# A change to a kernel

A Trainium2 kernel in Tile for eight cores. Each change is traced through the code before it is run; then its result is given, and at the end why.

## The inputs

From the reference program:

~~~python
kernel_name = 'mk_seq_postln_d1_jaxref_r8_56b916'
_drawn_inputs = setup_float32
def setup_float32(seed: int=0):
    np.random.seed(seed)
    _w = jnp.asarray
    def _L0_attn_setup():
        import jax, jax.numpy as jnp
        import numpy as np
        D_MODEL = 256
        N_QUERY = 4
        N_HEAD = 8
        D_HEAD = D_MODEL // (N_QUERY * N_HEAD)
        D_KV = D_HEAD * N_HEAD
        BATCH, SEQ = (2, 256)
        key = jax.random.key(0)
        ks = jax.random.split(key, 5)
        w_scale = 1.0 / np.sqrt(D_MODEL).astype(np.float32)
        x = jax.random.normal(ks[0], (BATCH, SEQ, D_MODEL), jnp.float32)
        Wq = jax.random.normal(ks[1], (D_MODEL, D_MODEL), jnp.float32) * w_scale
        Wk = jax.random.normal(ks[2], (D_KV, D_MODEL), jnp.float32) * w_scale
        Wv = jax.random.normal(ks[3], (D_KV, D_MODEL), jnp.float32) * w_scale
        memory = jax.random.normal(ks[4], (D_KV, D_KV), jnp.float32) * 0.02
        memory_norm = jnp.ones((D_KV, 1), jnp.float32)
        memory_weight = jnp.ones((1,), jnp.float32)
        return dict(x=x, Wq=Wq, Wk=Wk, Wv=Wv, memory=memory, memory_norm=memory_norm, memory_weight=memory_weight)
    _L0_attn_in = _L0_attn_setup()
    def _L0_ffn_setup():
        import jax, jax.numpy as jnp
        import numpy as np
        D_MODEL = 256
        D_EXPERT = 1024
        EPS = 1e-08
        def ternary_quant(w):
            scale = jnp.mean(jnp.abs(w)) + EPS
            q = jnp.clip(jnp.round(w / scale), -1.0, 1.0) * scale
            return w + jax.lax.stop_gradient(q - w)
        key = jax.random.key(0)
        k_x, k_up, k_gate, k_down = jax.random.split(key, 4)
        std_in = 1.0 / np.sqrt(D_MODEL)
        std_exp = 1.0 / np.sqrt(D_EXPERT)
        return {'x': jax.random.normal(k_x, (4, 256, D_MODEL), dtype=jnp.float32), 'W_up': jax.random.normal(k_up, (D_EXPERT, D_MODEL), dtype=jnp.float32) * std_in, 'W_gate': jax.random.normal(k_gate, (D_EXPERT, D_MODEL), dtype=jnp.float32) * std_in, 'W_down': jax.random.normal(k_down, (D_MODEL, D_EXPERT), dtype=jnp.float32) * std_exp}
    _L0_ffn_in = _L0_ffn_setup()
    _d = {'L0_attn_x': _L0_attn_in['x'], 'L0_attn_Wq': _L0_attn_in['Wq'], 'L0_attn_Wk': _L0_attn_in['Wk'], 'L0_attn_Wv': _L0_attn_in['Wv'], 'L0_attn_memory': _L0_attn_in['memory'], 'L0_attn_memory_norm': _L0_attn_in['memory_norm'], 'L0_attn_memory_weight': _L0_attn_in['memory_weight'], 'L0_ffn_W_up': _L0_ffn_in['W_up'], 'L0_ffn_W_gate': _L0_ffn_in['W_gate'], 'L0_ffn_W_down': _L0_ffn_in['W_down']}
    _x0 = _d['L0_attn_x']
    _d['L0_attn_x'] = jax.random.normal(jax.random.fold_in(jax.random.key(0), 1), (2, 1024, 256), dtype=_x0.dtype)
    del _x0
    return _d
def setup_float32(seed=0):
    import zlib
    import numpy as np
    out = dict(_drawn_inputs(seed))
    spreads = {'L0_attn_memory_norm': (1.0, 0.2)}
    factors = {}
    for name, (base, spread) in spreads.items():
        noise = np.random.default_rng([zlib.crc32(name.encode()), seed]).standard_normal(out[name].shape)
        drawn = base * np.exp(spread * noise) if base else spread * noise
        out[name] = jnp.asarray(drawn.astype(out[name].dtype))
    for name, factor in factors.items():
        out[name] = (out[name] * factor).astype(out[name].dtype)
    return out
def setup_inputs():
    return {k: jnp.asarray(v).astype(jnp.bfloat16) for k, v in setup_float32(0).items()}
~~~

## The kernel

This version passes the check below.

~~~python
import concourse.bass as bass
import concourse.tile as tile
from concourse import mybir
from concourse.libnrt import (
    PhysicalAddress,
    get_dma_mask_from_physical,
    logical_to_physical_core_id,
)
from concourse.masks import make_identity
FP32 = mybir.dt.float32
BF16 = mybir.dt.bfloat16
I32 = mybir.dt.int32
ALU = mybir.AluOpType
AF = mybir.ActivationFunctionType
AX = mybir.AxisListType
ENG = mybir.EngineType
NH, NQ, DH, D, T, E = 8, 4, 8, 256, 1024, 1024
SCALE = float(DH) ** -0.5
def input_shard_spec():
    return {"L0_attn_x": ("core_a", None, None)}
def compute(nc, tc, ins, ytiles, cp, wp, ppool, ps_s, ps_o, ps_m):
    x = ins["L0_attn_x"]
    wq, wk, wv = ins["L0_attn_Wq"], ins["L0_attn_Wk"], ins["L0_attn_Wv"]
    mem, mnorm, mweight = ins["L0_attn_memory"], ins["L0_attn_memory_norm"], ins["L0_attn_memory_weight"]
    wup, wgate, wdown = ins["L0_ffn_W_up"], ins["L0_ffn_W_gate"], ins["L0_ffn_W_down"]
    V, S, P, G, SP = nc.vector, nc.scalar, nc.tensor, nc.gpsimd, nc.sync
    xs = cp.tile([128, 4, 2, D], BF16, name="xs")
    wqs = cp.tile([128, 2, D], BF16, name="wqs")
    wks = cp.tile([64, D], BF16, name="wks")
    wvs = cp.tile([64, D], BF16, name="wvs")
    mem2b = cp.tile([128, 2, 65], BF16, name="mem2b")
    mw = cp.tile([128, 1], BF16, name="mw")
    ident = cp.tile([128, 128], BF16, name="ident")
    wqp = cp.tile([128, 2, NQ, 2, 128], BF16, name="wqp")
    wkp = cp.tile([128, 2, 2, 128], BF16, name="wkp")
    va = cp.tile([128, 8, NH, DH + 1], BF16, name="va")
    ones = cp.tile([128, 128], FP32, name="ones")
    wut = cp.tile([128, 2, E], BF16, name="wut")
    wgt = cp.tile([128, 2, E], BF16, name="wgt")
    wdt = cp.tile([128, 8, D], BF16, name="wdt")
    S.dma_start(out=wqs[:], in_=wq[:, :].rearrange("(o p) d -> p o d", p=128))
    S.dma_start(out=wks[:], in_=wk[:, :])
    S.preload_act_table(AF.Exp)
    V.memset(wqp[:].bitcast(I32), 0)
    make_identity(nc, ident[:])
    G.memset(wkp[:], 0.0)
    G.dma_start(out=wvs[:], in_=wv[:, :])
    G.memset(va[:, :, :, DH : DH + 1], 1.0)
    G.memset(ones[:], 1.0)
    G.dma_start(out=mw[:], in_=mweight[None, :].to_broadcast([128, 1]))
    mem2 = cp.tile([128, 2, 65], FP32, name="mem2")
    G.memset(mem2b[:], 0.0)
    for o in range(2):
        G.dma_start(out=mem2b[o * 64 : o * 64 + 64, o, 0:64], in_=mem[:, :])
        G.dma_start(out=mem2b[o * 64 : o * 64 + 64, o, 64:65], in_=mnorm[:, :])
    G.tensor_copy(mem2[:], mem2b[:])
    j = SP.partition_id() & 3
    for c in range(4):
        off = ((j + c) & 3) * 256
        SP.dma_start(
            out=xs[:, c, :, :],
            in_=x[0, bass.ds(off, 256), :].rearrange("(t p) d -> p t d", p=128),
        )
    SP.dma_start_transpose(out=wut[:], in_=wup[:, :])
    SP.dma_start_transpose(out=wgt[:], in_=wgate[:, :])
    SP.dma_start_transpose(out=wdt[:], in_=wdown[:, :])
    wvt = cp.tile([128, 2, 64], BF16, name="wvt")
    xt = cp.tile([128, 8, 2, 128], BF16, name="xt")
    kp = cp.tile([128, 2, T], BF16, name="kp")
    qp = cp.tile([128, 2, 2, NQ, 128], BF16, name="qp")
    h0 = ps_s.tile([128, 1536], FP32, name="h0", tag="s")
    h1 = ps_s.tile([128, 1536], FP32, name="h1", tag="s")
    ho = ps_o.tile([128, 512], FP32, name="ho", tag="o")
    hs = (h0, h1)
    wqT = [h[:, 0:128].bitcast(BF16) for h in hs]
    xT = [h[:, 512:640].bitcast(BF16).rearrange("p (dh t) -> p dh t", dh=2) for h in hs]
    q0 = [h[:, 1024:1280] for h in hs]
    k0 = h0[:, 128:384]
    wkT = ho[:, 0:64].bitcast(BF16).rearrange("p (dh q) -> p dh q", dh=2)
    for dh in range(2):
        for o in range(2):
            P.transpose(
                wqT[dh][:, o * 128 : (o + 1) * 128], wqs[:, o, dh * 128 : (dh + 1) * 128], ident[:]
            )
    wqp_v = wqp[:].rearrange("p dh q g (r i) -> p dh (q g r) i", r=4)
    V.tensor_copy(wqp_v[:, 0, :, 0:8], wqT[0].rearrange("p (n i) -> p n i", i=8))
    S.copy(wqp_v[:, 1, :, 0:8], wqT[1].rearrange("p (n i) -> p n i", i=8))
    wqc = cp.tile([128, 2, D], BF16, name="wqc")
    G.tensor_copy(wqc[:].rearrange("p dh (n i) -> p dh n i", i=8), wqp_v[:, :, :, 0:8])
    for dh in range(2):
        P.transpose(wkT[:, dh, :], wks[:, dh * 128 : (dh + 1) * 128], ident[0:64, 0:64])
    V.tensor_copy(
        wkp[:].rearrange("p dh g (r i) -> p (dh g r) i", r=4)[:, :, 0:8],
        wkT.rearrange("p dh (n i) -> p (dh n) i", i=8),
    )
    def x_transpose(dst, c, t):
        for dh in range(2):
            P.transpose(dst[:, dh, :], xs[:, c, t, dh * 128 : (dh + 1) * 128], ident[:])
    def k_proj(dst, g, lo, n):
        for dh in range(2):
            P.matmul(
                dst.rearrange("p (t s) -> p t s", t=n),
                wkp[:, dh, g, :],
                xt[:, lo : lo + n, dh, :],
                start=dh == 0,
                stop=dh == 1,
            )
    def q_proj(dst, g, b, qs=range(NQ)):
        for k, q in enumerate(qs):
            for dh in range(2):
                P.matmul(
                    dst[:, k * 128 : (k + 1) * 128],
                    wqp[:, dh, q, g, :],
                    xt[:, b, dh, :],
                    start=dh == 0,
                    stop=dh == 1,
                )
    def v_proj(dst, c):
        for t in range(2):
            for dh in range(2):
                P.matmul(
                    dst[:, t * 64 : (t + 1) * 64],
                    xt[:, c * 2 + t, dh, :],
                    wvt[:, dh, :],
                    start=dh == 0,
                    stop=dh == 1,
                )
    def v_evac(src, c):
        V.tensor_copy(
            va[:, 2 * c : 2 * c + 2, :, 0:8], src.rearrange("p (t h i) -> p t h i", t=2, h=NH)
        )
    x_transpose(xT[0], 0, 0)
    x_transpose(xT[1], 0, 1)
    S.copy(xt[:, 0], xT[0])
    V.tensor_copy(xt[:, 1], xT[1])
    k_proj(k0[:, 0:128], 0, 0, 1)
    q_proj(q0[0], 0, 0, (0, 1))
    V.tensor_copy(kp[:, 0, 0:128], k0[:, 0:128])
    q_proj(q0[1], 0, 0, (2, 3))
    k_proj(k0[:, 128:256], 0, 1, 1)
    S.copy(qp[:, 0, 0, 0:2, :], q0[0].rearrange("p (q s) -> p q s", q=2))
    V.tensor_copy(qp[:, 0, 0, 2:4, :], q0[1].rearrange("p (q s) -> p q s", q=2))
    V.tensor_copy(kp[:, 0, 128:256], k0[:, 128:256])
    order = [
        (t, h) for c in range(4) for g in range(2) for t in (2 * c, 2 * c + 1) for h in range(4 * g, 4 * g + 4)
    ]
    units = [(0, t, h) for t, h in order] + [(1, t, h) for t in range(8) for h in range(NH)]
    groups = [units[u : u + 3] for u in range(0, len(units), 3)]
    NG = len(groups)
    sc, pts, ops = {}, {}, {}
    def scores(i):
        sc[i] = ps_s.tile([128, 1536], FP32, name="sps", tag="s")
        for k, (b, t, h) in enumerate(groups[i]):
            g, r = h // 4, h % 4
            P.matmul(
                sc[i][:, k * 512 : (k + 1) * 512],
                kp[32 * r : 32 * r + 32, g, t * 128 : (t + 1) * 128],
                qp[32 * r : 32 * r + 32, g, b, :, :],
                start=True,
                stop=True,
            )
    def expo(i):
        n = len(groups[i]) * 512
        pts[i] = ppool.tile([128, 1536], BF16, name="pt")
        S.activation(pts[i][:, 0:n], sc[i][:, 0:n], AF.Exp, scale=SCALE)
    def pv(i):
        for k, (b, t, h) in enumerate(groups[i]):
            first = b not in ops
            if first:
                ops[b] = ps_o.tile([128, 512], FP32, name="ops", tag="o")
            for q in range(NQ):
                o = (q * NH + h) * (DH + 1)
                P.matmul(
                    ops[b][:, o : o + DH + 1],
                    pts[i][:, k * 512 + q * 128 : k * 512 + (q + 1) * 128],
                    va[:, t, h, :],
                    start=first and q == 0,
                    stop=t == 7,
                    skip_group_check=True,
                )
    scores(0)
    m = ps_m.tile([128, 512], FP32, name="m", tag="m")
    k_proj(m[:, 0:256], 1, 0, 2)
    V.tensor_copy(kp[:, 1, 0:256], m[:, 0:256])
    scores(1)
    for n, pool in ((0, ps_o), (1, ps_m)):
        q1 = pool.tile([128, 512], FP32, name="q1", tag="o" if n == 0 else "m")
        q_proj(q1, 1, 0, (2 * n, 2 * n + 1))
        V.tensor_copy(
            qp[:, 1, 0, 2 * n : 2 * n + 2, :], q1[:, 0:256].rearrange("p (q s) -> p q s", q=2)
        )
    def values0():
        mm = ps_m.tile([128, 512], FP32, name="m", tag="m")
        wvT = mm[:, 384:448].bitcast(BF16).rearrange("p (dh q) -> p dh q", dh=2)
        for dh in range(2):
            P.transpose(wvT[:, dh, :], wvs[:, dh * 128 : (dh + 1) * 128], ident[0:64, 0:64])
        V.tensor_copy(wvt[:], wvT)
        v_proj(mm[:, 256:384], 0)
        v_evac(mm[:, 256:384], 0)
    slots = {i: [] for i in range(NG)}
    def xchunk(c, vc):
        mm = ps_m.tile([128, 512], FP32, name="m", tag="m")
        if c is not None:
            xTc = mm[:, 0:256].bitcast(BF16).rearrange("p (t dh s) -> p t dh s", t=2, dh=2)
            for t in range(2):
                x_transpose(xTc[:, t], c, t)
            V.tensor_copy(xt[:, 2 * c : 2 * c + 2], xTc)
        if vc is not None:
            v_proj(mm[:, 256:384], vc)
            v_evac(mm[:, 256:384], vc)
    def kchunk(c, g):
        mm = ps_m.tile([128, 512], FP32, name="m", tag="m")
        k_proj(mm[:, 0:256], g, 2 * c, 2)
        V.tensor_copy(kp[:, g, c * 256 : (c + 1) * 256], mm[:, 0:256])
    for s0, c, vc in ((0, 1, None), (4, 2, 1), (8, 3, 2), (11, None, 3)):
        slots[s0].append(lambda c=c, vc=vc: xchunk(c, vc))
        if c is not None:
            slots[s0 + 1].append(lambda c=c: kchunk(c, 0))
            slots[s0 + 2].append(lambda c=c: kchunk(c, 1))
    def qb(g):
        mm = ps_m.tile([128, 512], FP32, name="m", tag="m")
        q_proj(mm, g, 1)
        V.tensor_copy(qp[:, g, 1, :, :], mm[:].rearrange("p (q s) -> p q s", q=NQ))
    slots[15].append(lambda: qb(0))
    slots[17].append(lambda: qb(1))
    sg = cp.tile([128, 2, 256], FP32, name="sg")
    qe = cp.tile([128, 2, 256], FP32, name="qe")
    base = cp.tile([128, 2, D], FP32, name="base")
    wmix = cp.tile([128, 1], FP32, name="wmix")
    wcmp = cp.tile([128, 1], FP32, name="wcmp")
    held = {}
    def qc():
        mm = ps_m.tile([128, 512], FP32, name="m", tag="m")
        held["qc"] = mm
        for o in range(2):
            for dh in range(2):
                P.matmul(
                    mm[:, o * 256 : (o + 1) * 256].rearrange("p (t s) -> p t s", t=2),
                    wqc[:, dh, o * 128 : (o + 1) * 128],
                    xt[:, 0:2, dh, :],
                    start=dh == 0,
                    stop=dh == 1,
                )
    def elu():
        mm = held["qc"][:].rearrange("p (o s) -> p o s", o=2)
        th = cp.tile([128, 1], FP32, name="th")
        S.activation(th[:], mw[:], AF.Tanh, scale=0.5)
        S.activation(qe[:], mm, AF.Exp)
        V.tensor_scalar(wmix[:], th[:], 0.5, 0.5, ALU.mult, ALU.add)
        V.tensor_scalar(wcmp[:], th[:], -0.5, 0.5, ALU.mult, ALU.add)
        V.tensor_scalar(qe[:], qe[:], 1.0, -1.0, ALU.min, ALU.add)
        V.scalar_tensor_tensor(sg[:], mm, 0.0, qe[:], ALU.max, ALU.add)
    def amem(b):
        mm = ps_m.tile([128, 512], FP32, name="m", tag="m")
        av = mm[:, 0:260].rearrange("p (q f) -> p q f", q=NQ)
        for o in range(2):
            P.matmul(
                mm[:, o * 130 : (o + 1) * 130],
                sg[:, o, b * 128 : (b + 1) * 128],
                mem2[:].rearrange("p o f -> p (o f)"),
                start=True,
                stop=True,
            )
        rd = wp.tile([128, NQ], FP32, name="rd")
        V.reciprocal(rd[:], av[:, :, 64])
        V.tensor_scalar(rd[:], rd[:], wmix[:], None, ALU.mult)
        bv = base[:, b, :].rearrange("p (q f) -> p q f", q=NQ)
        V.tensor_tensor(bv, av[:, :, 0:64], rd[:].unsqueeze(2).to_broadcast([128, NQ, 64]), ALU.mult)
        V.tensor_tensor(base[:, b, :], base[:, b, :], xs[:, 0, b, :], ALU.add)
    slots[12].append(qc)
    slots[14].append(elu)
    slots[18].append(lambda: amem(0))
    slots[20].append(lambda: amem(1))
    red = cp.tile([128, 12], FP32, name="red")
    scl = cp.tile([128, 3], FP32, name="scl")
    thr = cp.tile([128, 3], FP32, name="thr")
    nthr = cp.tile([128, 3], FP32, name="nthr")
    hsu = cp.tile([128, 1], FP32, name="hsu")
    call = cp.tile([128, 1], FP32, name="call")
    wts = (wut, wgt, wdt)
    tu = cp.tile([128, 2, E], BF16, name="tu")
    tg = cp.tile([128, 2, E], BF16, name="tg")
    td = cp.tile([128, 8, D], BF16, name="td")
    terns = (tu, tg, td)
    def flat(t):
        return t[:].rearrange("p a b -> p (a b)")
    def abs_piece(k, i):
        V.tensor_reduce(
            red[:, k * 4 + i : k * 4 + i + 1],
            flat(wts[k])[:, i * 512 : (i + 1) * 512],
            AX.X,
            ALU.add,
            apply_absolute_value=True,
        )
    for n in range(12):
        slots[3 + n].append(lambda n=n: abs_piece(n // 4, n % 4))
    def scales():
        mm = ps_m.tile([128, 512], FP32, name="m", tag="m")
        P.matmul(mm[:, 0:12], ones[:], red[:], start=True, stop=True)
        V.tensor_reduce(scl[:], mm[:, 0:12].rearrange("p (k i) -> p k i", k=3), AX.X, ALU.add)
        V.tensor_scalar(scl[:], scl[:], 1.0 / (D * E), 1e-8, ALU.mult, ALU.add)
        V.tensor_scalar(thr[:], scl[:], 0.5, None, ALU.mult)
        V.tensor_scalar(nthr[:], scl[:], -0.5, None, ALU.mult)
        V.tensor_copy(hsu[:], thr[:, 0:1])
        V.tensor_tensor(call[:], scl[:, 1:2], scl[:, 2:3], ALU.mult)
        V.tensor_tensor(call[:], call[:], hsu[:], ALU.mult)
    def ternary(k, i):
        w = flat(wts[k])[:, i * 1024 : (i + 1) * 1024]
        o = flat(terns[k])[:, i * 1024 : (i + 1) * 1024]
        neg = wp.tile([128, 1024], BF16, name="neg")
        G.tensor_scalar(neg[:], w, nthr[:, k : k + 1], None, ALU.is_lt)
        G.tensor_scalar(o, w, thr[:, k : k + 1], None, ALU.is_gt)
        G.tensor_tensor(o, o, neg[:], ALU.subtract)
    slots[16].append(scales)
    for s0, k, i in ((17, 0, 0), (18, 0, 1), (19, 1, 0), (20, 1, 1), (23, 2, 0), (24, 2, 1)):
        slots[s0].append(lambda k=k, i=i: ternary(k, i))
    def layernorm(dsts, src, tag):
        st = wp.tile([128, 6], FP32, name="st" + tag)
        ag = wp.tile([128, 2], FP32, name="ag" + tag)
        v = wp.tile([128, 1], FP32, name="v" + tag)
        w = wp.tile([128, 1], FP32, name="w" + tag)
        y0 = wp.tile([128, 1], FP32, name="ya" + tag)
        y1 = wp.tile([128, 1], FP32, name="yb" + tag)
        y2 = wp.tile([128, 1], FP32, name="yc" + tag)
        a0 = wp.tile([128, 1], FP32, name="aa" + tag)
        a1 = wp.tile([128, 1], FP32, name="ab" + tag)
        V.bn_stats(st[:], src)
        V.bn_aggr(ag[:], st[:])
        V.tensor_scalar(v[:], ag[:, 1:2], 1e-5, None, ALU.add)
        V.tensor_scalar(
            y0[:].bitcast(I32), v[:].bitcast(I32), -0.5, float(0x5F3759DF), ALU.mult, ALU.add
        )
        V.tensor_scalar(w[:], v[:], 0.0625, None, ALU.mult)
        V.scalar_tensor_tensor(a0[:], y0[:], v[:], y0[:], ALU.mult, ALU.mult)
        V.scalar_tensor_tensor(y1[:], a0[:], -3.0, y0[:], ALU.add, ALU.mult)
        V.scalar_tensor_tensor(a1[:], y1[:], w[:], y1[:], ALU.mult, ALU.mult)
        V.scalar_tensor_tensor(y2[:], a1[:], -0.75, y1[:], ALU.add, ALU.mult)
        for d in dsts:
            V.tensor_scalar(d, src, ag[:, 0:1], y2[:], ALU.subtract, ALU.mult)
    class Tail:
        def __init__(self, b):
            self.b = b
            self.t = {}
            self.dps = None
        def norm1(self):
            rec = wp.tile([128, NQ * NH], FP32, name="rec")
            ov = ops[self.b][:, 0:288].rearrange("p (n e) -> p n e", e=DH + 1)
            V.reciprocal(rec[:], ov[:, :, DH])
            xr = wp.tile([128, D], FP32, name="xr")
            V.scalar_tensor_tensor(
                xr[:].rearrange("p (n i) -> p n i", i=DH),
                ov[:, :, 0:DH],
                wcmp[:],
                rec[:].unsqueeze(2).to_broadcast([128, NQ * NH, DH]),
                ALU.mult,
                ALU.mult,
            )
            V.tensor_tensor(xr[:], xr[:], base[:, self.b, :], ALU.add)
            self.x1 = wp.tile([128, D], FP32, name="x1")
            self.x1b = wp.tile([128, D], BF16, name="x1b")
            layernorm([self.x1b[:], self.x1[:]], xr[:], "a")
        def trans(self):
            tps = ps_m.tile([128, 512], FP32, name="m", tag="m")
            tv = tps[:, 0:128].bitcast(BF16)
            for dh in range(2):
                P.transpose(
                    tv[:, dh * 128 : (dh + 1) * 128], self.x1b[:, dh * 128 : (dh + 1) * 128], ident[:]
                )
            self.x1t = wp.tile([128, 2, 128], BF16, name="x1t")
            V.tensor_copy(self.x1t[:], tv.rearrange("p (a s) -> p a s", a=2))
            self.hid = wp.tile([128, 8, 128], BF16, name="hid")
            return tps
        def up(self, e0, n, u=None, g=None):
            if u is None:
                f = ps_m.tile([128, 512], FP32, name="m", tag="m")
                u, g = f[:, 0 : n * 128], f[:, 256 : 256 + n * 128]
            for dst, w in ((u, tu), (g, tg)):
                for k in range(n):
                    for dh in range(2):
                        P.matmul(
                            dst[:, k * 128 : (k + 1) * 128],
                            w[:, dh, (e0 + k) * 128 : (e0 + k + 1) * 128],
                            self.x1t[:, dh, :],
                            start=dh == 0,
                            stop=dh == 1,
                        )
            self.t[e0] = (n, u, g)
        def act(self, e0):
            n, u, g = self.t[e0]
            t = wp.tile([128, 512], FP32, name="t")
            tv = t[:, 0 : n * 128]
            S.activation(tv, u, AF.Tanh, scale=hsu[:])
            V.scalar_tensor_tensor(tv, tv, 1.0, u, ALU.add, ALU.mult)
            V.tensor_tensor(
                self.hid[:, e0 : e0 + n, :].rearrange("p a s -> p (a s)"), tv, g, ALU.mult
            )
        def down(self, ks):
            if 0 in ks and self.dps is None:
                self.dps = ps_m.tile([128, 512], FP32, name="m", tag="m")
            for k in ks:
                P.matmul(
                    self.dps[:, 0:256], self.hid[:, k, :], td[:, k, :], start=k == 0, stop=k == 7
                )
        def norm2(self):
            z = wp.tile([128, D], FP32, name="z")
            V.scalar_tensor_tensor(
                z[:], self.dps[:, 0:256], call[:], self.x1[:], ALU.mult, ALU.add
            )
            layernorm([ytiles[self.b][:]], z[:], "b")
    ta, tb = Tail(0), Tail(1)
    def warm(n):
        mm = ps_m.tile([128, 512], FP32, name="m", tag="m")
        for _ in range(n):
            P.matmul(mm[:], tu[:, 0, 0:128], tu[:, 0, 0:512], start=True, stop=True)
    for i in (40, 41, 42):
        slots[i].append(lambda: warm(2))
    slots[21].append(ta.norm1)
    slots[25].append(ta.trans)
    for n in range(4):
        slots[26 + 2 * n].append(lambda n=n: ta.up(2 * n, 2))
        slots[28 + 2 * n].insert(0, lambda n=n: ta.act(2 * n))
    slots[36].append(lambda: ta.down(range(0, 4)))
    slots[37].append(lambda: ta.down(range(4, 8)))
    slots[37].append(ta.norm2)
    yield
    for i in range(NG):
        expo(i)
        if i + 2 < NG:
            scores(i + 2)
        if i == 0:
            values0()
        pv(i)
        for f in slots[i]:
            f()
    tb.norm1()
    warm(9)
    fm = tb.trans()
    f0 = ps_s.tile([128, 1536], FP32, name="sps", tag="s")
    f1 = ps_s.tile([128, 1536], FP32, name="sps", tag="s")
    fo = ps_o.tile([128, 512], FP32, name="fo", tag="o")
    banks = [f0[:, 0:256], f0[:, 512:768], f0[:, 1024:1280]]
    banks += [f1[:, 0:256], f1[:, 512:768], f1[:, 1024:1280], fo[:, 0:256], fm[:, 256:512]]
    tb.dps = f0[:, 0:512]
    for n in range(4):
        tb.up(2 * n, 2, banks[2 * n], banks[2 * n + 1])
        tb.act(2 * n)
        if n > 0:
            tb.down((2 * n - 2, 2 * n - 1))
    tb.down((6, 7))
    tb.norm2()
def kernel(tc, ins, outs):
    nc = tc.nc
    out = outs[0]
    with (
        tc.tile_pool(name="const", bufs=1) as cp,
        tc.tile_pool(name="work", bufs=2) as wp,
        tc.tile_pool(name="pp", bufs=3) as ppool,
        tc.tile_pool(name="ps_s", bufs=2, space=bass.MemoryType.PSUM) as ps_s,
        tc.tile_pool(name="ps_o", bufs=1, space=bass.MemoryType.PSUM) as ps_o,
        tc.tile_pool(name="ps_m", bufs=1, space=bass.MemoryType.PSUM) as ps_m,
    ):
        recv = cp.tile([128, 2, 8, D], BF16, name="recv")
        ytiles = [cp.tile([128, D], BF16, name="y%d" % b) for b in range(2)]
        out_v = out[:, :, :].flatten_outer_dims().rearrange("(r b p) d -> p b r d", b=2, p=128)
        with (
            tc.manual_schedule(engines={ENG.PE, ENG.Activation, ENG.DVE, ENG.Pool, ENG.SP}),
        ):
            stages = compute(nc, tc, ins, ytiles, cp, wp, ppool, ps_s, ps_o, ps_m)
            next(stages)
            with tc.collective(replica_groups=[list(range(8))], shared_outs=[recv[:]], sems=2) as cc:
                for _ in stages:
                    pass
                gather(nc, tc, cc, out_v, recv, ytiles)
def gather(nc, tc, cc, out_v, recv, ytiles):
    for arm in tc.SwitchCoreId([ENG.Pool, ENG.SP, ENG.Activation]):
        node = arm.pa.node_id
        rank = arm.logical % 8
        root = logical_to_physical_core_id(arm.logical - rank, node, trn_type="TRN2")
        if rank == 0:
            cc.wait_entry_barrier(synchronizes=[recv[:]])
            for b in range(2):
                nc.scalar.dma_start(out=out_v[:, b, 0, :], in_=ytiles[b][:])
            for b in range(2):
                total = 0
                for rr in range(1, 8):
                    src = logical_to_physical_core_id(arm.logical + rr, node, trn_type="TRN2")
                    total += bin(get_dma_mask_from_physical(src, root)).count("1")
                cc.wait_inc(cc.sems[b], total, acquire=[recv[:, b]])
                nc.sync.dma_start(out=out_v[:, b, 1:8, :], in_=recv[:, b, 1:8, :])
        else:
            me = arm.pa.phys
            pa = PhysicalAddress.from_phys(root, node_id=node)
            for b in range(2):
                cc.remote_dma(
                    recv[:, b, rank, :],
                    ytiles[b][:],
                    remote_sem=cc.sems[b],
                    pid=pa.pnc,
                    routing_id=pa.rid,
                    dma_engine_mask=get_dma_mask_from_physical(me, root),
                )
~~~

## The check

Each version is built for the chip and then run in the instruction-level simulator with its race detector on. The run must end, and the outputs must be finite and agree with the reference within bounds. A version can fail by a data race, a semaphore race, a deadlock, NaN or inf, wrong values, a read of memory that it has not written, or a refusal by the build. The simulator fills memory that was never written with NaN and refuses most reads of bytes that still belong to an earlier tile. Tile gives a tile its slot at its first write; tiles of one tag take their slots in the order in which the code first writes them, while other ready work may be reordered; a deadlock over slots is found when the kernel is built.

## Change 1, to the kernel above

~~~diff
--- before.py
+++ after.py
@@ -189,40 +189,48 @@
         V.tensor_copy(
             qp[:, 1, 0, 2 * n : 2 * n + 2, :], q1[:, 0:256].rearrange("p (q s) -> p q s", q=2)
         )
-    def values0():
-        mm = ps_m.tile([128, 512], FP32, name="m", tag="m")
+    slots = {i: [] for i in range(NG)}
+    def xchunk(c, vc, wv_too=False):
+        mm = ps_m.tile([128, 512], FP32, name="m", tag="m")
+        xTc = mm[:, 0:256].bitcast(BF16).rearrange("p (t dh s) -> p t dh s", t=2, dh=2)
         wvT = mm[:, 384:448].bitcast(BF16).rearrange("p (dh q) -> p dh q", dh=2)
-        for dh in range(2):
-            P.transpose(wvT[:, dh, :], wvs[:, dh * 128 : (dh + 1) * 128], ident[0:64, 0:64])
-        V.tensor_copy(wvt[:], wvT)
-        v_proj(mm[:, 256:384], 0)
-        v_evac(mm[:, 256:384], 0)
-    slots = {i: [] for i in range(NG)}
-    def xchunk(c, vc):
-        mm = ps_m.tile([128, 512], FP32, name="m", tag="m")
+        if vc is not None:
+            v_proj(mm[:, 256:384], vc)
+        if wv_too:
+            for dh in range(2):
+                P.transpose(wvT[:, dh, :], wvs[:, dh * 128 : (dh + 1) * 128], ident[0:64, 0:64])
         if c is not None:
-            xTc = mm[:, 0:256].bitcast(BF16).rearrange("p (t dh s) -> p t dh s", t=2, dh=2)
             for t in range(2):
                 x_transpose(xTc[:, t], c, t)
             V.tensor_copy(xt[:, 2 * c : 2 * c + 2], xTc)
+        if wv_too:
+            V.tensor_copy(wvt[:], wvT)
+        if vc is not None:
+            v_evac(mm[:, 256:384], vc)
+    def kchunk(c, g, vc=None):
+        mm = ps_m.tile([128, 512], FP32, name="m", tag="m")
         if vc is not None:
             v_proj(mm[:, 256:384], vc)
+        k_proj(mm[:, 0:256], g, 2 * c, 2)
+        if vc is not None:
             v_evac(mm[:, 256:384], vc)
-    def kchunk(c, g):
-        mm = ps_m.tile([128, 512], FP32, name="m", tag="m")
-        k_proj(mm[:, 0:256], g, 2 * c, 2)
         V.tensor_copy(kp[:, g, c * 256 : (c + 1) * 256], mm[:, 0:256])
-    for s0, c, vc in ((0, 1, None), (4, 2, 1), (8, 3, 2), (11, None, 3)):
-        slots[s0].append(lambda c=c, vc=vc: xchunk(c, vc))
-        if c is not None:
-            slots[s0 + 1].append(lambda c=c: kchunk(c, 0))
-            slots[s0 + 2].append(lambda c=c: kchunk(c, 1))
+    slots[0].append(lambda: xchunk(1, None, True))
+    slots[1].append(lambda: kchunk(1, 0, 0))
+    slots[2].append(lambda: kchunk(1, 1))
+    slots[4].append(lambda: xchunk(2, 1))
+    slots[5].append(lambda: kchunk(2, 0))
+    slots[6].append(lambda: kchunk(2, 1))
+    slots[8].append(lambda: xchunk(3, 2))
+    slots[9].append(lambda: kchunk(3, 0))
+    slots[10].append(lambda: kchunk(3, 1))
+    slots[11].append(lambda: xchunk(None, 3))
     def qb(g):
         mm = ps_m.tile([128, 512], FP32, name="m", tag="m")
         q_proj(mm, g, 1)
         V.tensor_copy(qp[:, g, 1, :, :], mm[:].rearrange("p (q s) -> p q s", q=NQ))
-    slots[15].append(lambda: qb(0))
-    slots[17].append(lambda: qb(1))
+    slots[3].append(lambda: qb(0))
+    slots[7].append(lambda: qb(1))
     sg = cp.tile([128, 2, 256], FP32, name="sg")
     qe = cp.tile([128, 2, 256], FP32, name="qe")
     base = cp.tile([128, 2, D], FP32, name="base")
@@ -267,10 +275,10 @@
         bv = base[:, b, :].rearrange("p (q f) -> p q f", q=NQ)
         V.tensor_tensor(bv, av[:, :, 0:64], rd[:].unsqueeze(2).to_broadcast([128, NQ, 64]), ALU.mult)
         V.tensor_tensor(base[:, b, :], base[:, b, :], xs[:, 0, b, :], ALU.add)
-    slots[12].append(qc)
-    slots[14].append(elu)
-    slots[18].append(lambda: amem(0))
-    slots[20].append(lambda: amem(1))
+    slots[13].append(qc)
+    slots[15].append(elu)
+    slots[17].append(lambda: amem(0))
+    slots[19].append(lambda: amem(1))
     red = cp.tile([128, 12], FP32, name="red")
     scl = cp.tile([128, 3], FP32, name="scl")
     thr = cp.tile([128, 3], FP32, name="thr")
@@ -293,7 +301,7 @@
             apply_absolute_value=True,
         )
     for n in range(12):
-        slots[3 + n].append(lambda n=n: abs_piece(n // 4, n % 4))
+        slots[n].append(lambda n=n: abs_piece(n // 4, n % 4))
     def scales():
         mm = ps_m.tile([128, 512], FP32, name="m", tag="m")
         P.matmul(mm[:, 0:12], ones[:], red[:], start=True, stop=True)
@@ -305,14 +313,18 @@
         V.tensor_tensor(call[:], scl[:, 1:2], scl[:, 2:3], ALU.mult)
         V.tensor_tensor(call[:], call[:], hsu[:], ALU.mult)
     def ternary(k, i):
-        w = flat(wts[k])[:, i * 1024 : (i + 1) * 1024]
-        o = flat(terns[k])[:, i * 1024 : (i + 1) * 1024]
+        n = wts[k].shape[1] if k < 2 else 4
+        if k < 2:
+            w, o = wts[k][:, :, i * 512 : (i + 1) * 512], terns[k][:, :, i * 512 : (i + 1) * 512]
+        else:
+            w, o = wts[k][:, i * 4 : (i + 1) * 4, :], terns[k][:, i * 4 : (i + 1) * 4, :]
         neg = wp.tile([128, 1024], BF16, name="neg")
-        G.tensor_scalar(neg[:], w, nthr[:, k : k + 1], None, ALU.is_lt)
-        G.tensor_scalar(o, w, thr[:, k : k + 1], None, ALU.is_gt)
-        G.tensor_tensor(o, o, neg[:], ALU.subtract)
-    slots[16].append(scales)
-    for s0, k, i in ((17, 0, 0), (18, 0, 1), (19, 1, 0), (20, 1, 1), (23, 2, 0), (24, 2, 1)):
+        nv = neg[:].rearrange("p (a b) -> p a b", a=n)
+        V.tensor_scalar(nv, w, nthr[:, k : k + 1], None, ALU.is_lt)
+        V.tensor_scalar(o, w, thr[:, k : k + 1], None, ALU.is_gt)
+        V.tensor_tensor(o, o, nv, ALU.subtract)
+    slots[12].append(scales)
+    for s0, k, i in ((13, 0, 0), (14, 1, 0), (16, 0, 1), (18, 1, 1), (24, 2, 0), (27, 2, 1)):
         slots[s0].append(lambda k=k, i=i: ternary(k, i))
     def layernorm(dsts, src, tag):
         st = wp.tile([128, 6], FP32, name="st" + tag)
@@ -384,9 +396,10 @@
                             start=dh == 0,
                             stop=dh == 1,
                         )
-            self.t[e0] = (n, u, g)
-        def act(self, e0):
-            n, u, g = self.t[e0]
+            for k in range(0, n, 2):
+                self.t[e0 + k] = (u[:, k * 128 : (k + 2) * 128], g[:, k * 128 : (k + 2) * 128])
+        def act(self, e0, n=2):
+            u, g = self.t[e0]
             t = wp.tile([128, 512], FP32, name="t")
             tv = t[:, 0 : n * 128]
             S.activation(tv, u, AF.Tanh, scale=hsu[:])
@@ -412,41 +425,40 @@
         mm = ps_m.tile([128, 512], FP32, name="m", tag="m")
         for _ in range(n):
             P.matmul(mm[:], tu[:, 0, 0:128], tu[:, 0, 0:512], start=True, stop=True)
-    for i in (40, 41, 42):
-        slots[i].append(lambda: warm(2))
-    slots[21].append(ta.norm1)
-    slots[25].append(ta.trans)
+    slots[26].append(ta.trans)
     for n in range(4):
-        slots[26 + 2 * n].append(lambda n=n: ta.up(2 * n, 2))
-        slots[28 + 2 * n].insert(0, lambda n=n: ta.act(2 * n))
-    slots[36].append(lambda: ta.down(range(0, 4)))
-    slots[37].append(lambda: ta.down(range(4, 8)))
-    slots[37].append(ta.norm2)
+        slots[27 + 2 * n].append(lambda n=n: ta.up(2 * n, 2))
+        slots[29 + 2 * n].insert(0, lambda n=n: ta.act(2 * n))
+    slots[37].append(lambda: ta.down(range(0, 4)))
+    slots[38].append(lambda: ta.down(range(4, 8)))
+    slots[38].append(ta.norm2)
+    slots[40].append(lambda: warm(2))
+    slots[41].append(lambda: warm(1))
     yield
     for i in range(NG):
         expo(i)
         if i + 2 < NG:
             scores(i + 2)
-        if i == 0:
-            values0()
-        pv(i)
         for f in slots[i]:
             f()
+        if 0 < i <= NG - 3:
+            pv(i - 1)
+        if i >= NG - 3:
+            pv(i)
+        if i == 22:
+            ta.norm1()
     tb.norm1()
-    warm(9)
-    fm = tb.trans()
+    warm(8)
+    tb.trans()
     f0 = ps_s.tile([128, 1536], FP32, name="sps", tag="s")
     f1 = ps_s.tile([128, 1536], FP32, name="sps", tag="s")
-    fo = ps_o.tile([128, 512], FP32, name="fo", tag="o")
-    banks = [f0[:, 0:256], f0[:, 512:768], f0[:, 1024:1280]]
-    banks += [f1[:, 0:256], f1[:, 512:768], f1[:, 1024:1280], fo[:, 0:256], fm[:, 256:512]]
-    tb.dps = f0[:, 0:512]
-    for n in range(4):
-        tb.up(2 * n, 2, banks[2 * n], banks[2 * n + 1])
-        tb.act(2 * n)
-        if n > 0:
-            tb.down((2 * n - 2, 2 * n - 1))
-    tb.down((6, 7))
+    tb.dps = ps_o.tile([128, 512], FP32, name="fo", tag="o")
+    tb.up(0, 2, f0[:, 0:256], f0[:, 512:768])
+    tb.up(2, 2, f0[:, 1024:1280], f1[:, 0:256])
+    tb.up(4, 4, f1[:, 512:1024], f1[:, 1024:1536])
+    for e0 in range(0, 8, 2):
+        tb.act(e0, 2)
+        tb.down((e0, e0 + 1))
     tb.norm2()
 def kernel(tc, ins, outs):
     nc = tc.nc
@@ -454,7 +466,7 @@
     with (
         tc.tile_pool(name="const", bufs=1) as cp,
         tc.tile_pool(name="work", bufs=2) as wp,
-        tc.tile_pool(name="pp", bufs=3) as ppool,
+        tc.tile_pool(name="pp", bufs=4) as ppool,
         tc.tile_pool(name="ps_s", bufs=2, space=bass.MemoryType.PSUM) as ps_s,
         tc.tile_pool(name="ps_o", bufs=1, space=bass.MemoryType.PSUM) as ps_o,
         tc.tile_pool(name="ps_m", bufs=1, space=bass.MemoryType.PSUM) as ps_m,
~~~

### Trace

1. The diff, in order.
- `values0` is removed. `xchunk` gains `wv_too`; its order becomes v_proj, wv transposes, x transposes, then evacuations (tag "m", one bank).
- `kchunk` gains `vc`, using columns 256:384 of its own "m" tile.
- qb moves to slots 3 and 7; qc/elu/amem move to 13/15/17/19; abs pieces move to slots 0..11; scales moves to 12.
- `ternary` goes from Pool to DVE with 3-D views, at slots 13, 14, 16, 18, 24, 27.
- `up` files pairs in `self.t`; `act` takes `n=2`.
- Tail-0 slots move by one, and the warm calls change.
- The loop runs `pv(i - 1)` after the slots, and `ta.norm1` moves to i == 22.
- The final tail uses f0 and f1, plus a "o" tile for `dps`.
- `pp` goes from 3 to 4 buffers.

2. Is every `pv` run exactly once? There are 128 units in groups of 3, so NG = 43. At i=0, `0 < i` is false and nothing runs. i=1 runs pv(0), and i=20 runs pv(19). i=40 runs pv(39) by the first test and pv(40) by the second. i=41 and i=42 run pv(41) and pv(42). All 43 run once, in order, each after its expo.

3. Does `va` hold each chunk before `pv` reads it?
- Chunk 0 is evacuated in slot 1 by `kchunk(1, 0, 0)`; pv(0) follows later in trip 1. Its `wvt` is written in slot 0 by `V.tensor_copy(wvt[:], wvT)`, ahead of that v_proj.
- Chunk 1 begins at unit 16, group 5; pv(5) is in trip 6, and the evacuation is in slot 4.
- Chunk 2 begins at unit 32, group 10, trip 11; the evacuation is in slot 8.
- Chunk 3 begins at unit 48, group 16, trip 17; the evacuation is in slot 11.

The `xt` inputs of chunk 0 are filled before the loop; those of chunks 1 to 3 come from slots 0, 4 and 8, each earlier than the v_proj that reads them. Every read has a writer ahead of it.

4. Are `kp` and `qp` ready for `scores(i + 2)`, which precedes the slots of trip i? Chunk 1 g=0 is first used by scores(5) in trip 3, and its kchunk is in slot 1. Chunk 1 g=1 is group 8, trip 6, written in slot 2. Chunk 3 g=0 is group 16, trip 14, written in slot 9. b=1 starts at unit 64, group 21, trip 19; qb is in slots 3 and 7, and reads `xt[:, 1]`, filled before the loop.

5. Does the new order inside one "m" bank damage a partial sum? In `xchunk(2, 1)` the v_proj pairs finish (dh 0 start, dh 1 stop) before any transpose. In `kchunk(1, 0, 0)` v_proj finishes before k_proj's start. The Trainium skill's PSUM page states that a first matmul clears the bank's written-bits and not its data, so a finished group keeps its values. All DVE reads in both functions now follow the last PE write to that bank. The columns 0:256, 256:384 and 384:448 are disjoint.

6. Can tag "m", with one buffer, stall for ever? The only tile held across slots early on is qc's: written in slot 13, read by elu in slot 15. Slot 13's second entry and slot 14 are ternary calls without PSUM. Scales in slot 12 is drained first, by the DVE reduce. amem runs in 17 and 19, with ternary alone in 16 and 18. In tail 0, trans is in 26 and up(0) in 27; act(0) is inserted at the head of 29, before up(2); act(6) runs in 35. `dps` lives over 37 and 38, and warm comes at 40. In each case the reader is coded before the next first write, so no cycle forms.

7. Tag "o" at the batch change: pv(21) holds unit 63 (b=0), then units 64 and 65 (b=1). The first write of `ops[1]` needs `ops[0]` released, yet norm1 is coded after it. Could PE and DVE block each other? PE pauses at the k=1 matmul. DVE reaches norm1 after amem and the ternary calls up to slot 18; slots 20 to 22 are empty. norm1's reads of `ops[0]` need only the k=0 matmuls, `wcmp` (slot 15) and `rec`; none needs PE work past the pause. scores(24) precedes it in PE order. DVE frees the bank and PE goes on.

8. `pts` with 4 buffers: expo(4) needs pv(0), coded in trip 1; expo(42) needs pv(38), trip 39. scores(i+2) needs only expo(i). No cycle. The growth is 3 KiB per partition, which is small.

9. `ternary` on DVE. For k<2, `n = 2` and w is [128, 2, 512]; for k=2, n = 4 and w is [128, 4, 256]. `neg` of 1024 splits to match both times. The halves cover each weight completely. Operands are in SBUF from partition 0, with fp32 [128, 1] scalars and one in-place subtract element for element. `thr` and `nthr` come from slot 12. tu and tg are done by slot 18, before up in 27; td is done by 27, before down in 37; warm reads tu at 40. `red` has all 12 columns by slot 11. Waiting on the weight DMAs earlier costs time only, since the transposes on SP depend on nothing in the loop.

10. `up` and `act` indices. up(0,2) stores t[0] in f0 banks 0 and 1; up(2,2) stores t[2] in f0 bank 2 and f1 bank 0; up(4,4) fills 512 columns in each of f1 banks 1 and 2, storing t[4] and t[6]. act(6) reads columns 256:512 of each. `hid` slices 0..7 are all written before the matching down.

11. Bank conflict in the last tail: u of t[4] and t[6] share f1 bank 1. ACT's tanh of act(6) may overlap DVE's `V.scalar_tensor_tensor(tv, tv, 1.0, u, ...)` of act(4), two reads that no data links. The skill's PSUM page counts read against read as a collision. Tile, however, orders any same-bank pair of two engines within one tensor, and both are f1. The added wait makes tanh(6) follow DVE's read for act(4), which never waits on tanh(6). PE writes to f1 all precede both acts.

12. `tb.dps` on tag "o" is first written in down((0, 1)), after norm1 of tail 1 has read `ops[1]`. It is alone in its bank, with start at k=0 and stop at k=7. `fm` is no longer needed. The gather and its semaphores are untouched; `ytiles` have the same writers.

13. Weighing: no fault remains. The riskiest new accesses are the shared f1 bank 1 reads, closed by Tile's same-bank ordering, and the `ops[1]` handover, closed by `ta.norm1()` directly after `pv(i - 1)` at i == 22. The forecast is that the version passes.

Verdict before the run: it passes the check (chance of passing: 88 in 100).

### Result

The version passed the check.

## Why change 1 passed

A near version read memory that it had not written, or went out of bounds:

~~~text
concourse.bass_interp.WorkerFailure: Worker process crashed during simulation: 1 (exit code 1), 2 (exit code 1), 3 (exit code 1), 4 (exit code 1), 5 (exit code 1), 6 (exit code 1), 7 (exit code 1), 8 (exit code 1)
Worker 1 raised RuntimeError: Attempt to read data for sbuf tensor va_126 (id: 18) accessed memory that's partially uninitialized
(The other workers' errors are in this exception's `raised`, and on stderr.)
~~~

From that version to this one:

~~~diff
--- before.py
+++ after.py
@@ -426,12 +426,11 @@
         for _ in range(n):
             P.matmul(mm[:], tu[:, 0, 0:128], tu[:, 0, 0:512], start=True, stop=True)
-    slots[21].append(ta.norm1)
-    slots[25].append(ta.trans)
+    slots[26].append(ta.trans)
     for n in range(4):
-        slots[26 + 2 * n].append(lambda n=n: ta.up(2 * n, 2))
-        slots[28 + 2 * n].insert(0, lambda n=n: ta.act(2 * n))
-    slots[36].append(lambda: ta.down(range(0, 4)))
-    slots[37].append(lambda: ta.down(range(4, 8)))
-    slots[37].append(ta.norm2)
+        slots[27 + 2 * n].append(lambda n=n: ta.up(2 * n, 2))
+        slots[29 + 2 * n].insert(0, lambda n=n: ta.act(2 * n))
+    slots[37].append(lambda: ta.down(range(0, 4)))
+    slots[38].append(lambda: ta.down(range(4, 8)))
+    slots[38].append(ta.norm2)
     slots[40].append(lambda: warm(2))
     slots[41].append(lambda: warm(1))
@@ -441,14 +440,12 @@
         if i + 2 < NG:
             scores(i + 2)
-        if i < NG - 3:
-            if i > 0:
-                pv(i - 1)
-        elif i == NG - 3:
-            pv(i - 1)
-            pv(i)
-        else:
-            pv(i)
         for f in slots[i]:
             f()
+        if 0 < i <= NG - 3:
+            pv(i - 1)
+        if i >= NG - 3:
+            pv(i)
+        if i == 22:
+            ta.norm1()
     tb.norm1()
     warm(8)
~~~

The tightest place is the values of chunk 0. `values0()` used to write `wvt` and `va` in trip 0, ahead of `pv(0)`. After the change the evacuation for chunk 0 sits in slot 1, in `slots[1].append(lambda: kchunk(1, 0, 0))`, and `pv(0)` also belongs to trip 1. The order inside that trip decides.

Here the loop runs `for f in slots[i]:` first and `if 0 < i <= NG - 3:` with `pv(i - 1)` after it. So `v_evac(mm[:, 256:384], vc)` fills columns 0:8 of `va[:, 0:2]` before the matmuls read `va[:, t, h, :]`. Here Tile by itself can draw a read's dependency only on a write that the code makes earlier.

The near version had `pv(i - 1)` before the slots. In trip 1 `pv(0)` then read `va` of t = 0 when only the ones column, from the `G.memset` of `va[:, :, :, DH : DH + 1]`, was written. The message fits: `va_126` is "partially uninitialized". The message names the tensor but not the instruction; only `pv` reads `va`, and `pv(0)` in trip 1 is the only call coded ahead of its chunk's evacuation, since later chunks are evacuated at least one trip ahead (chunk 1: slot 4 against trip 6).

The deciding rule, a read must follow its writer in code order, comes from the code and the message.

The trace in hindsight. Step 3 decided it: "`pv(0)` follows later in trip 1". Its other counts hold: pv(5) in trip 6, pv(10) in trip 11, pv(16) in trip 17, with evacuations in slots 4, 8 and 11.

Step 7 holds: `slots[20]` to `slots[22]` get no call, `ta.norm1()` stands in trip 22 after the slots, and `amem(1)` in slot 19 needs no PE work past the pause.

The pass settles the doubts over the `ops` handover and the build's slot cycles. Step 11 rests on Tile's same-bank ordering; on a chip it is not run.

To carry over. When a producer is moved from before a software-pipelined loop's consumer into that loop's per-trip slots, run the first trip that consumes and check that the slot calls stand before the consumer within that trip, not just in the same trip.
